# A change to a kernel

A Trainium2 kernel in raw Bass. Each change is traced through the code before it is run; then its result is given, and at the end why.

## The inputs

From the reference program:

~~~python
kernel_name = 'mk_decoder_preln_d2_seqx_r8_96b17c'
~~~

The reference program's inputs, by name, type and shape:

~~~text
x: float32 [4, 512, 128]
ctx_1024: float32 [4, 32, 128]
mask_1xSxS2_ff0: float32 [1, 512, 32]
mask_BxS2_bf0: bool [4, 32]
L0_attn_W_in: float32 [128, 4096]
L0_attn_b_in: float32 [4096]
L0_attn_W_out: float32 [1024, 128]
L0_attn_b_out: float32 [128]
L0_xattn_kernel_q: float32 [1, 1, 128, 128]
L0_xattn_kernel_k: float32 [1, 1, 128, 128]
L0_xattn_kernel_v: float32 [1, 1, 128, 128]
L0_xattn_bias_q: float32 [128]
L0_xattn_bias_k: float32 [128]
L0_xattn_bias_v: float32 [128]
L0_ffn_q_w: float32 [128, 128]
L0_ffn_q_b: float32 [128]
L0_ffn_k_w: float32 [128, 64]
L0_ffn_k_b: float32 [64]
L0_ffn_v_w: float32 [128, 64]
L0_ffn_v_b: float32 [64]
L0_ffn_o_w: float32 [128, 128]
L0_ffn_o_b: float32 [128]
L0_ffn_router_w: float32 [128, 8]
L0_ffn_router_b: float32 [8]
L0_ffn_w1: float32 [8, 128, 256]
L0_ffn_b1: float32 [8, 256]
L0_ffn_w2: float32 [8, 256, 128]
L0_ffn_b2: float32 [8, 128]
L1_attn_wq: float32 [128, 1024]
L1_attn_wk: float32 [128, 1024]
L1_attn_wv: float32 [128, 1024]
L1_attn_wo: float32 [1024, 128]
L1_attn_q_norm_w: float32 [1024]
L1_attn_k_norm_w: float32 [1024]
L1_xattn_Wq: float32 [128, 128]
L1_xattn_bq: float32 [128]
L1_xattn_Wkv: float32 [128, 256]
L1_xattn_bkv: float32 [256]
L1_xattn_Wout: float32 [128, 128]
L1_xattn_bout: float32 [128]
L1_ffn_w_gate: float32 [352, 128]
L1_ffn_w_up: float32 [352, 128]
L1_ffn_w_down: float32 [128, 352]
~~~

## The kernel

This version passes the check below. Parts that the changes do not touch are left out, as marked.

~~~python
from contextlib import ExitStack
import numpy as np
import concourse.bass as bass
from concourse import mybir
P = 128
B = 4
S = 512
QT = S // P
CK = 32
BANK = 512
BANKS = 8
H0, E0 = 16, 64
PAIRS = H0 // 2
UNITS = B * PAIRS
EPS0 = 1e-4
HC, KPH, HDC = 16, 4, 8
GROUPS = HC // 4
NE, FE = 8, 256
HD1 = 8
WINDOW = 16
NEG = -1e9
TILES1 = [(0, 128, 0, 0), (128, 112, 112, 1), (240, 112, 224, 1), (352, 112, 336, 1), (464, 48, 384, 2)]
HX, DX = 16, 8
FI = 352
FCH = [(0, 128), (128, 128), (256, 96)]
BLK = 16
ALU = mybir.AluOpType
ACT = mybir.ActivationFunctionType
AX = mybir.AxisListType
F32 = mybir.dt.float32
BF16 = mybir.dt.bfloat16
U32 = mybir.dt.uint32
U8 = mybir.dt.uint8
def constant_columns():
    cols = {}
    part = np.arange(P)
    cols["ident"] = np.eye(P)
    half = part // E0
    cols["pairsum"] = (half[:, None] == half[None, :]).astype(np.float32)
    cols["ones"] = np.ones((P, P))
    row, head = part % 32, part // 32
    term = row // KPH
    q_part = np.array([0, 0, 1, 0, 2, 1, 0, 0])[term]
    k_part = np.array([0, 1, 0, 2, 0, 1, 0, 0])[term]
    for name, which in (("q", q_part), ("k", k_part)):
        cols[f"{name}_less_high"] = -(which >= 1).astype(np.float32)[:, None]
        cols[f"{name}_less_mid"] = -(which == 2).astype(np.float32)[:, None]
    cols["head_rows"] = (head[:, None] == np.arange(4)[None, :]).astype(np.float32)
    cols["eps_w"] = np.full((P, 1), EPS0)
    cols["eps_ln"] = np.full((P, 1), 1e-5)
    cols["eps_rms"] = np.full((P, 1), 1e-6)
    cols["xhead"] = (part[:, None] // DX == np.arange(HX)[None, :]).astype(np.float32)
    vmask = np.zeros((P, 4, P))
    for g in range(4):
        vmask[:, g, :] = (part[None, :] // DX == (4 * g + head)[:, None])
    cols["vhead"] = vmask.reshape(P, -1)
    cols["turn"] = np.tile(np.arange(NE, 0, -1)[None, :], (P, 1))
    return cols
def window_bias():
    slopes = (2.0 ** (-8.0 / HD1)) ** np.arange(HD1)
    out = np.zeros((3, P, HD1, P), np.float32)
    for kind, off in enumerate((0, 16, 80)):
        rel = np.arange(P)[None, :] - off - np.arange(P)[:, None]
        for h in range(HD1):
            out[kind, :, h, :] = np.where((rel > 0) | (rel < -WINDOW), NEG, slopes[h] * rel)
    return out.transpose(1, 0, 2, 3).reshape(P, -1)
def constant_places():
    at, places = 0, {}
    for name, a in constant_columns().items():
        places[name] = (at, a.shape[1])
# ... lines 71 to 77 stand in the diff
    def project_queries(u):
        return [(("QA", u), 1, [("mq_scaled", 2 * u + 1), ("mq_squared", 2 * u + 1)]),
                (("QB", u), 1, [("mq_scaled", 2 * u + 2), ("mq_squared", 2 * u + 2)]),
                (("G", u), 1, [("g_sb", u + 1)])]
    def key_norms(u):
        return [(("k2", u), 1, [("k2_sb", u + 1)])]
    def weighted_values(u):
        return [(("PV", u), 1, [("h_done", u + 1)]), (("RS", u), 1, [("rs_log", u + 1)])]
    jobs += project_keys(0) + project_queries(0) + key_norms(0)
    for u in range(UNITS):
        jobs += [(("S", u, c), 1, [("guarded", 8 * u + c + 1)]) for c in range(8)]
        if u + 1 < UNITS:
            jobs += project_keys(u + 1)
        if u >= 1:
# ... lines 92 to 97 stand in the diff
        if p == 0 and 1 <= b < B:
            jobs += [(("ln", 1, b - 1), 1, [("xt_ready", B + b)])]
    jobs += weighted_values(UNITS - 1) + [(("out0", B - 1), 1, [("x_new", B)])]
    jobs += [(("tb", 1), 1, [("bias_cols", 2)]), (("xmask", 0), 1, [("mask_sb", 1)]), (("ctxT", 0), 1, [("ctxT_sb", 1)]),
             (("xk", 0), 1, [("xk_sb", 1)]), (("xv", 0), 1, [("xv_sum", 1)])]
    jobs += [(("ln", 1, B - 1), 1, [("xt_ready", 2 * B)])]
    jobs += [(("xq", b), 1, [("xq_sb", b + 1)]) for b in range(B)]
    jobs += [(("xs", b), 1, [("xs_relu", b + 1)]) for b in range(B)]
    jobs += [(("xo", b), 1, [("x_new", B + b + 1)]) for b in range(B)]
    jobs += [(("ln", 2, b), 1, [("xt_ready", 2 * B + b + 1)]) for b in range(B)]
    jobs += stage_c_jobs()
    jobs += stage_d_jobs()
    jobs += stage_e_jobs()
    jobs += stage_f_jobs()
    return jobs
def stage_c_jobs():
    jobs = [(("tb", 2), 1, [("expand_cols", 1)])]
    def prepare(w):
        value = [(("cV", w // GROUPS), 1, [("c_v", w // GROUPS + 1)])] if w % GROUPS == 0 else []
        return value + [(("cQ", w), 1, [("c_high", 2 * w + 1)]), (("cK", w), 1, [("c_high", 2 * w + 2)])]
    def maxima(w, i):
        return [(("cS", w, i), 2, [("c_max", 8 * w + i + 1)])]
    def turned_max(w):
        return [(("cM", w), 1, [("c_qm", w + 1)])]
    def back(w):
        b, g = divmod(w, GROUPS)
        return [(("cA", w), 1, [("c_ao", w + 1)])] + (
            [(("cT", b), 1, [("c_aot", b + 1)]), (("cO", b), 1, [("c_mla", b + 1)])] if g == GROUPS - 1 else [])
    last = B * GROUPS - 1
    jobs += prepare(0)
    for i in range(8):
        jobs += maxima(0, i)
    jobs += prepare(1) + turned_max(0)
    for w in range(last + 1):
        for i in range(8):
            if w < last:
                jobs += maxima(w + 1, i)
            jobs += [(("cP", w, i), 2, [("c_exp", 8 * w + i + 1)])]
        if w + 2 <= last:
            jobs += prepare(w + 2)
        if w < last:
            jobs += turned_max(w + 1)
        jobs += [(("cV4", w), 1, [("c_aos", w + 1)])]
        if w:
            jobs += back(w - 1)
    jobs += back(last)
    jobs += [(("rt", 0), 1, [("r_logits", 1)])]
    jobs += [(("gt", i), 1, [("gram_turned", i + 1)]) for i in range(4)]
    jobs += [(("gg", m), 1, [("gram", m + 1)]) for m in range(2)]
    jobs += [(("rc", b), 1, [("r_ct", b + 1)]) for b in range(B)]
    jobs += [(("h1", 0, c), 1, [("h1_ready", c + 1)]) for c in range(2)]
    for i in range(B * NE):
        if i + 1 < B * NE:
            jobs += [(("h1", i + 1, c), 1, [("h1_ready", 2 * (i + 1) + c + 1)]) for c in range(2)]
        if i % NE == 0:
            jobs += [(("b2", i // NE), 1, [("acc_set", i // NE + 1)])]
        jobs += [(("h2", i), 1, [("weighed", i + 1)])]
        b, e = divmod(i, NE)
        if b and e == 3:
            jobs += [(("ln", 3, b - 1), 1, [("xt_ready", 3 * B + b)])]
        if b and e == 5:
            jobs += norm_jobs(b - 1)
    jobs += [(("fW", i), 1, [("f_w", i + 1)]) for i in range(3)]
    return jobs
def norm_jobs(b):
    return [(("z", b, m), 1, [("zy", 2 * b + m + 1)]) for m in range(2)]
def stage_d_jobs():
    jobs = [(("yt", 0, m), 1, [("xqk", m + 1)]) for m in range(2)]
    steps = B * len(TILES1)
    def start(n):
        b, ti = divmod(n, len(TILES1))
        out = []
        if ti == 0:
            for h in range(HD1):
                out += [(("dQ", b, h), 1, [("d_q", HD1 * b + h + 1)]), (("dK", b, h), 1, [("d_k", HD1 * b + h + 1)])]
            if b + 1 < B:
                out += [(("yt", b + 1, m), 1, [("xqk", 2 * (b + 1) + m + 1)]) for m in range(2)]
        return out + [(("dS", n), 2, [("d_biased", n + 1)]), (("dV", n), 2, [("d_v", n + 1)])]
    def finish(n):
        out = [(("dY", n), 2, [("d_y", n + 1)])]
        b, ti = divmod(n, len(TILES1))
        return out + ([(("out1", b), 1, [("x_new", 3 * B + b + 1)])] if ti == len(TILES1) - 1 else [])
    jobs += start(0) + [(("ln", 3, B - 1), 1, [("xt_ready", 4 * B)])] + norm_jobs(B - 1) + start(1)
    for n in range(steps):
# ... lines 182 to 185 left out
        if n >= 8 and (n - 3) % len(TILES1) == 0:
            jobs += [(("ln", 4, n // len(TILES1) - 1), 1, [("xt_ready", 4 * B + n // len(TILES1))])]
        jobs += [(("dT", n), 2, [("d_pt", n + 1)])]
    return jobs + finish(steps - 1)
def stage_e_jobs():
    jobs = [(("eK", 0), 1, [("e_k", 1)])]
    jobs += [(("eV", b), 1, [("e_v4", b + 1)]) for b in range(B)]
    jobs += [(("ln", 4, B - 1), 1, [("xt_ready", 5 * B)])]
# ... lines 194 to 220 left out
    jobs = []
# ... lines 222 to 246 left out
def decoder_kernel(nc, a, out):
    places, n_consts = constant_places()
    placed = place_jobs(psum_jobs())
    with ExitStack() as ctx:
# ... lines 251 to 253 left out
        def sem(name):
            if name not in sems:
                sems[name] = ctx.enter_context(nc.semaphore(name))
            return sems[name]
# ... lines 258 to 458 left out
        for name in ("bv_in", "cols_in", "win_first_in", "out_done", "consts_in", "win_in", "rows_in",
                     "bcast_in", "xw_in", "identb_ready", "bias_cols", "ln_stats", "ln_log", "ln_rstd", "ln_y",
                     "xt_ready", "dve_chain", "mq_scaled", "mq_squared", "k_sb", "ksq", "v_sb", "g_sb",
                     "k2_sb", "guarded", "rooted", "logged", "w_ready", "w_paired", "w_summed", "rs_log",
                     "rs_inv", "gr", "h_done", "x_biased", "x_new", "mask_sb", "xk_sb", "xv_sum", "xv_sb",
# ... lines 464 to 472 left out
        def tensor_c(pe, begin, done, ln_turn):
# ... lines 474 to 479 left out
            def prepare(w):
                b, g = divmod(w, GROUPS)
                if g == 0:
                    pe.wait_ge(sem("xt_ready"), 2 * B + b + 1)
# ... lines 484 to 597 left out
            for i in range(B * NE):
# ... lines 599 to 614 left out
                if early(i, 3) is not None:
                    ln_turn(3, early(i, 3))
# ... lines 617 to 627 left out
        def scalar_c(act, rstd, xt_out):
# ... lines 629 to 686 left out
            for i in range(B * NE):
# ... lines 688 to 692 left out
                if early(i, 1) is not None:
                    act.preload_act_table_set("natural_log_exp_and_others")
                    rstd(3, early(i, 1))
                if early(i, 4) is not None:
                    xt_out(3, early(i, 4))
# ... lines 698 to 715 left out
        def vector_c(dve, link, stats, normalize):
# ... lines 717 to 827 left out
            for i in range(B * NE):
                b, e = divmod(i, NE)
                if early(i, 0) is not None:
                    stats(3, early(i, 0))
                if early(i, 2) is not None:
                    normalize(3, early(i, 2))
# ... lines 834 to 875 left out
        def norms(pe, begin, done, b):
            pe.wait_ge(sem("xt_ready"), 3 * B + b + 1)
# ... lines 878 to 883 left out
        def tensor_d(pe, begin, done, ln_turn):
# ... lines 885 to 934 left out
            ln_turn(3, B - 1)
            norms(pe, begin, done, B - 1)
            start(1)
            for n in range(STEPS1):
# ... lines 939 to 942 left out
                if turn_next(n) is not None:
                    ln_turn(4, turn_next(n))
# ... lines 945 to 957 left out
        def scalar_d(act, rstd, xt_out):
            act.preload_act_table_set("natural_log_exp_and_others")
            rstd(3, B - 1)
# ... lines 961 to 986 left out
            xt_out(3, B - 1)
# ... lines 988 to 990 left out
            for n in range(STEPS1):
                if n:
                    turned(n - 1)
                if stats_next(n - 1) is not None:
                    rstd(4, stats_next(n - 1))
# ... lines 996 to 999 left out
                if turn_next(n) is not None:
                    xt_out(4, turn_next(n))
# ... lines 1002 to 1011 left out
        def vector_d(dve, link, stats, normalize, add_to_stream):
            stats(3, B - 1)
# ... lines 1014 to 1060 left out
            normalize(3, B - 1)
# ... lines 1062 to 1064 left out
            for n in range(STEPS1):
                weights(n)
                if stats_next(n - 2) is not None:
                    normalize(4, stats_next(n - 2))
# ... lines 1069 to 1072 left out
                if stats_next(n) is not None:
                    stats(4, stats_next(n))
# ... lines 1075 to 1077 left out
        def tensor_e(pe, begin, done, ln_turn):
# ... lines 1079 to 1085 left out
            ln_turn(4, B - 1)
            for b in range(B):
                pe.wait_ge(sem("xt_ready"), 4 * B + b + 1)
# ... lines 1089 to 1139 left out
        def scalar_e(act, rstd, xt_out):
# ... lines 1141 to 1145 left out
            rstd(4, B - 1)
            xt_out(4, B - 1)
# ... lines 1148 to 1159 left out
            for n in range(STEPS + 3):
                b, t = divmod(n, QT)
                if t == 1 and b >= 2:
                    rstd(5, b - 2)
# ... lines 1164 to 1181 left out
        def vector_e(dve, link, stats, normalize, add_to_stream):
            stats(4, B - 1)
# ... lines 1184 to 1188 left out
            normalize(4, B - 1)
# ... lines 1190 to 1219 left out
            for n in range(STEPS + 2):
# ... lines 1221 to 1227 left out
                if b >= 2 and t == 0:
                    dve.wait_ge(sem("xb4"), b - 1)
                    add_to_stream(4, b - 2, ("eX", b - 2))
                    stats(5, b - 2)
                if b >= 2 and t == 1:
                    normalize(5, b - 2)
# ... lines 1234 to 1239 left out
            stats(5, B - 1)
# ... lines 1241 to 1247 left out
        def pool_e(pool):
            pool.wait_ge(sem("e_weights_in"), 16 * 6)
            def add_bias(b):
                pool.wait_ge(sem("ln_y"), 4 * B + b + 1)
                pool.tensor_tensor(X[:, b], X[:, b], EW["bias_out"].unsqueeze(1).to_broadcast([P, QT, P]),
                                   ALU.add).then_inc(sem("xb4"), 1)
            for b in range(B - 1):
                add_bias(b)
# ... lines 1256 to 1259 left out
            for n in range(STEPS + 2):
# ... lines 1261 to 1266 left out
                if n == 6:
                    add_bias(B - 1)
# ... lines 1269 to 1345 left out
        def scalar_f(act, rstd):
# ... lines 1347 to 1352 left out
            for n in range(STEPSF):
# ... lines 1354 to 1357 left out
                if n == 0:
                    act.preload_act_table_set("natural_log_exp_and_others")
                    rstd(5, B - 1)
# ... lines 1361 to 1372 left out
        def vector_f(dve, link, normalize):
# ... lines 1374 to 1378 left out
            for n in range(STEPSF):
                if n:
                    hidden(dve, link, n, add)
                if n == 1:
                    normalize(5, B - 1)
# ... lines 1384 to 1450 left out
                              ("bias_out", a["L1_xattn_bout"].partition_broadcast(P))):
                sp.dma_start(EW[name], src).then_inc(sem("e_weights_in"), 16)
            for b in range(B):
                sp.wait_ge(sem("x_final"), QT // 2 * (b + 1))
                sp.dma_start(out[b].rearrange("(t p) d -> p t d", p=P), X[:, b]).then_inc(sem("out_done"), 16)
            sp.wait_ge(sem("out_done"), 16 * B)
        @block.tensor
        def _(pe):
            order = iter(placed)
            def begin(key):
                assert next(order) == key, key
                for name, value in placed[key][3].items():
                    pe.wait_ge(sem(name), value)
                return bank(key)
            def done(mm, key):
                mm.then_inc(full_sem[placed[key][0]], 1)
            def transposes(key, src):
                o = begin(key)
                for t in range(QT):
                    mm = pe.transpose(o[:, t * P:(t + 1) * P], src[:, t, :], ident)
                done(mm, key)
            def ln_turn(k, b):
                pe.wait_ge(sem("ln_y"), k * B + b + 1)
                transposes(("ln", k, b), Y[:, b])
            def wpair(p, kind):
                return WKVG[:, kind, 2 * p:2 * p + 2, :].rearrange("p h e -> p (h e)")
            def project_keys(u):
                b, p = divmod(u, PAIRS)
                o = begin(("K", u))
                done(pe.matmul(o, wpair(p, 0), XT[:, b], start=True, stop=True), ("K", u))
                o = begin(("V", u))
                for kt in range(QT):
                    mm = pe.matmul(o[:, kt * P:(kt + 1) * P], XT[:, b, kt * P:(kt + 1) * P], wpair(p, 1),
                                   start=True, stop=True)
                done(mm, ("V", u))
            def project_queries(u):
                b, p = divmod(u, PAIRS)
                for hd, key in ((0, "QA"), (1, "QB")):
                    o = begin((key, u))
                    w = WQ[:, 2 * p + hd].rearrange("p a e -> p (a e)")
                    done(pe.matmul(o, w, XT[:, b], start=True, stop=True), (key, u))
                o = begin(("G", u))
                done(pe.matmul(o, wpair(p, 2), XT[:, b], start=True, stop=True), ("G", u))
            def key_norms(u):
                o = begin(("k2", u))
                pe.wait_ge(sem("ksq"), 2 * u + 2)
                for kt in range(QT):
                    mm = pe.matmul(o[:, kt * P:(kt + 1) * P], KSQ[:, kt * P:(kt + 1) * P], const("pairsum"),
                                   start=True, stop=True)
                done(mm, ("k2", u))
            def scores(u):
                pe.wait_ge(sem("mq_scaled"), 2 * u + 2)
                pe.wait_ge(sem("mq_squared"), 2 * u + 2)
                pe.wait_ge(sem("k_sb"), 2 * u + 2)
                for c in range(8):
                    hd, kt = divmod(c, QT)
                    o = begin(("S", u, c))
                    done(pe.matmul(o, SK[:, hd, kt * P:(kt + 1) * P], MQ[:, hd, :], start=True, stop=True),
                         ("S", u, c))
            def weighted_values(u):
                pe.wait_ge(sem("w_ready"), 2 * u + 2)
                pe.wait_ge(sem("v_sb"), u + 1)
                o = begin(("PV", u))
                for kt in range(QT):
                    for hd in range(2):
                        mm = pe.matmul(o[hd * 64:hd * 64 + 64, :], VA[:, u % 3, kt, hd * 64:hd * 64 + 64],
                                       D[:, u % 2, hd, kt, :], start=kt == 0, stop=kt == QT - 1)
                done(mm, ("PV", u))
                pe.wait_ge(sem("w_summed"), 2 * u + 2)
                o = begin(("RS", u))
                for hd in range(2):
                    mm = pe.matmul(o[hd * 64:hd * 64 + 64, :], const("ones")[:, 0:64], WSUM[:, u % 2, hd, :],
                                   start=True, stop=True)
                done(mm, ("RS", u))
            def project_out(b):
                pe.wait_ge(sem("h_done"), (b + 1) * PAIRS)
                o = begin(("out0", b))
                for t in range(QT):
                    for p in range(PAIRS):
                        mm = pe.matmul(o[:, t * P:(t + 1) * P], HT[:, b % 2, p, t * P:(t + 1) * P], Wout[:, p, :],
# ... lines 1531 to 1538 stand in the diff
            pe.wait_ge(sem("win_first_in"), 16 * 5)
            pe.wait_ge(sem("xt_ready"), 1)
            project_keys(0)
            project_queries(0)
            key_norms(0)
            for u in range(UNITS):
                scores(u)
                if u == 0:
                    pe.wait_ge(sem("win_in"), 16 * 5)
                if u + 1 < UNITS:
                    project_keys(u + 1)
                if u >= 1:
                    weighted_values(u - 1)
# ... lines 1552 to 1557 stand in the diff
                    project_out((u - 2) // PAIRS)
                if added(u, 2) is not None:
                    ln_turn(1, added(u, 2))
            weighted_values(UNITS - 1)
            project_out(B - 1)
            pe.wait_ge(sem("cols_in"), 16 * len(NCOL))
            o = begin(("tb", 1))
            done(pe.transpose(o[:, 0:N_COLS], NROW[0:N_COLS, :], ident[0:N_COLS, 0:N_COLS]), ("tb", 1))
            pe.wait_ge(sem("xw_in"), 16 * 9)
            transposes(("xmask", 0), MSK)
            o = begin(("ctxT", 0))
            done(pe.transpose(o[:, 0:P], CTX[:], ident), ("ctxT", 0))
            pe.wait_ge(sem("ctxT_sb"), 1)
            o = begin(("xk", 0))
            done(pe.matmul(o[:, 0:P], XK[:, 1, :], CTXT[:], start=True, stop=True), ("xk", 0))
            o = begin(("xv", 0))
            done(pe.matmul(o[:, 0:P], CTXT[:], XK[:, 2, :], start=True, stop=True), ("xv", 0))
            ln_turn(1, B - 1)
            for b in range(B):
                pe.wait_ge(sem("xt_ready"), B + b + 1)
                o = begin(("xq", b))
                done(pe.matmul(o, XK[:, 0, :], XT[:, b], start=True, stop=True), ("xq", b))
            pe.wait_ge(sem("xk_sb"), 1)
            for b in range(B):
                pe.wait_ge(sem("xq_sb"), b + 1)
                o = begin(("xs", b))
                done(pe.matmul(o[b * CK:(b + 1) * CK, :], xkT[:, b * CK:(b + 1) * CK], xqT[:, b],
                               start=True, stop=True), ("xs", b))
            pe.wait_ge(sem("xv_sb"), 1)
            for b in range(B):
                pe.wait_ge(sem("logits"), b + 1)
                o = begin(("xo", b))
                r = slice(b * CK, (b + 1) * CK)
                for t in range(QT):
                    mm = pe.matmul(o[:, t * P:(t + 1) * P], LT[r, b, t * P:(t + 1) * P], xv[r, :],
                                   start=True, stop=True)
                done(mm, ("xo", b))
            for b in range(B):
                ln_turn(2, b)
            tensor_c(pe, begin, done, ln_turn)
            tensor_d(pe, begin, done, ln_turn)
            tensor_e(pe, begin, done, ln_turn)
            tensor_f(pe, begin, done)
        @block.scalar
        def _(act):
            def rstd(k, b, eps="eps_ln"):
                act.wait_ge(sem("ln_stats"), k * B + b + 1)
                act.activation(RSTD[:, b, 0], MV[:, b, :, 1], ACT.Ln, bias=const(eps)).then_inc(sem("ln_log"), 1)
                act.wait_ge(sem("ln_log"), k * B + b + 1)
                act.activation(RSTD[:, b, 1], RSTD[:, b, 0], ACT.Exp, scale=-0.5).then_inc(sem("ln_rstd"), 1)
            def xt_out(k, b):
                full(act, ("ln", k, b))
                act.copy(XT[:, b], bank(("ln", k, b))).then_inc(sem("xt_ready"), 1)
            def squares(u):
                p = u % PAIRS
                for hd, key in ((0, "QA"), (1, "QB")):
                    full(act, (key, u))
                    r = slice(64, 128) if hd == 0 else slice(0, 64)
                    c = 4 * (2 * p + hd)
                    act.activation(MQ[r, hd, :], bank((key, u))[r, :], ACT.Square,
                                   bias=BT0[r, c:c + 1]).then_inc(sem("mq_squared"), 1)
            def root(u, hd):
                act.wait_ge(sem("guarded"), 8 * u + 4 * hd + 4)
                d = D[:, u % 2, hd].rearrange("p k q -> p (k q)")
                act.activation(d, d, ACT.Sqrt).then_inc(sem("rooted"), 1)
            def weights(u):
                act.preload_act_table_set("natural_log_exp_and_others")
                for hd in range(2):
                    d = D[:, u % 2, hd].rearrange("p k q -> p (k q)")
                    act.wait_ge(sem("rooted"), 2 * u + hd + 1)
                    act.activation(d, d, ACT.Ln, bias=const("eps_w")).then_inc(sem("logged"), 1)
                    if hd == 0 and u >= 1:
                        row_sums(u - 1)
                    if hd == 0 and u + 1 < UNITS:
                        squares(u + 1)
                for hd in range(2):
                    d = D[:, u % 2, hd].rearrange("p k q -> p (k q)")
                    act.wait_ge(sem("logged"), 2 * u + hd + 1)
                    act.activation(d, d, ACT.Exp, scale=-2.0).then_inc(sem("w_ready"), 1)
            def row_sums(u):
                full(act, ("RS", u))
                if u >= 1:
                    act.wait_ge(sem("rs_inv"), u)
                act.activation(LR, bank(("RS", u)), ACT.Ln, bias=const("eps_w")).then_inc(sem("rs_log"), 1)
                act.wait_ge(sem("rs_log"), u + 1)
                if u >= 1:
                    act.wait_ge(sem("gr"), u)
# ... lines 1645 to 1660 stand in the diff
                    xt_out(1, added(u, 2))
            row_sums(UNITS - 1)
            full(act, ("xmask", 0))
            act.wait_ge(sem("h_done"), UNITS)
            act.copy(MT, bank(("xmask", 0))).then_inc(sem("mask_sb"), 1)
            full(act, ("ctxT", 0))
            act.copy(CTXT[:], bank(("ctxT", 0))[:, 0:P]).then_inc(sem("ctxT_sb"), 1)
            full(act, ("xk", 0))
            act.wait_ge(sem("bias_cols"), 2)
            c = NCOL["L0_xattn_bias_k"]
            act.activation(xkT, bank(("xk", 0))[:, 0:P], ACT.Relu, bias=BN[:, c:c + 1]).then_inc(sem("xk_sb"), 1)
            rstd(1, B - 1)
            xt_out(1, B - 1)
            c = NCOL["L0_xattn_bias_q"]
            for b in range(B):
                full(act, ("xq", b))
                act.activation(xqT[:, b], bank(("xq", b)), ACT.Relu, bias=BN[:, c:c + 1]).then_inc(sem("xq_sb"), 1)
            for b in range(B):
                full(act, ("xs", b))
                r = slice(b * CK, (b + 1) * CK)
                act.activation(LT[r, b], bank(("xs", b))[r, :], ACT.Relu,
                               scale=float(1 / np.sqrt(P))).then_inc(sem("xs_relu"), 1)
            for b in range(B):
                rstd(2, b)
            for b in range(B):
                xt_out(2, b)
            scalar_c(act, rstd, xt_out)
            scalar_d(act, rstd, xt_out)
            scalar_e(act, rstd, xt_out)
            scalar_f(act, rstd)
        @block.vector
        def _(dve):
            steps = [0]
            def link(ins):
                steps[0] += 1
                ins.then_inc(sem("dve_chain"), 1)
                dve.wait_ge(sem("dve_chain"), steps[0])
            def stats(k, b):
                if k:
                    dve.wait_ge(sem("x_new"), (k - 1) * B + b + 1)
                else:
                    dve.wait_ge(sem(f"x_in{b}"), 16)
                for t in range(QT):
                    ins = dve.bn_stats(STAT[:, b, t, :], X[:, b, t, :])
                link(ins)
                for t in range(QT):
                    ins = dve.bn_aggr(MV[:, b, t, :], STAT[:, b, t, :])
                ins.then_inc(sem("ln_stats"), 1)
            def normalize(k, b):
                dve.wait_ge(sem("ln_rstd"), k * B + b + 1)
                dve.wait_ge(sem("ln_stats"), k * B + b + 1)
                for t in range(QT):
# ... lines 1713 to 1724 stand in the diff
                for hd in range(2):
                    r = slice(hd * 64, hd * 64 + 64)
                    c = 4 * (2 * p + hd) + 1
                    dve.tensor_scalar(SK[r, hd, :], bank(("K", u))[r, :], BT0[r, c:c + 1], None,
                                      ALU.add).then_inc(sem("k_sb"), 1)
                dve.wait_ge(sem("k_sb"), 2 * u + 2)
                for hd in range(2):
                    r = slice(hd * 64, hd * 64 + 64)
                    dve.tensor_tensor(KSQ[r, :], SK[r, hd, :], SK[r, hd, :], ALU.mult).then_inc(sem("ksq"), 1)
                full(dve, ("V", u))
                dve.tensor_tensor(VA[:, u % 3], bank(("V", u)).rearrange("p (k e) -> p k e", k=QT),
                                  BV[:, 2 * p:2 * p + 2, :].rearrange("p h e -> p (h e)").unsqueeze(1)
                                  .to_broadcast([P, QT, P]), ALU.add).then_inc(sem("v_sb"), 1)
            def evacuate_queries(u):
                p = u % PAIRS
                for hd, key in ((0, "QA"), (1, "QB")):
                    full(dve, (key, u))
                    r = slice(hd * 64, hd * 64 + 64)
                    c = 4 * (2 * p + hd)
                    dve.tensor_scalar(MQ[r, hd, :], bank((key, u))[r, :], BT0[r, c:c + 1], -2.0,
                                      ALU.add, ALU.mult).then_inc(sem("mq_scaled"), 1)
            def evacuate_gates(u):
                p = u % PAIRS
                full(dve, ("G", u))
                if u >= 3:
                    dve.wait_ge(sem("gr"), u - 2)
                dve.tensor_scalar(GA[:, u % 3, :], bank(("G", u)), BGP[:, p:p + 1], None, ALU.add
                                  ).then_inc(sem("g_sb"), 1)
            def key_norms(u):
                full(dve, ("k2", u))
                dve.tensor_copy(K2[:, u % 2], bank(("k2", u)).rearrange("p (k h e) -> p k h e", k=QT, h=2)[:, :, :, 0]
                                ).then_inc(sem("k2_sb"), 1)
            def guard(u, c):
                hd, kt = divmod(c, QT)
                if c == 0:
                    dve.wait_ge(sem("k2_sb"), u + 1)
                full(dve, ("S", u, c))
                dve.tensor_scalar(D[:, u % 2, hd, kt, :], bank(("S", u, c)), K2[:, u % 2, kt, hd:hd + 1], 1e-30,
                                  ALU.add, ALU.max).then_inc(sem("guarded"), 1)
            def gated(u):
                full(dve, ("PV", u))
                dve.wait_ge(sem("gr"), u + 1)
                b, p = divmod(u, PAIRS)
                dve.tensor_tensor(HT[:, b % 2, p, :], bank(("PV", u)), GR, ALU.mult).then_inc(sem("h_done"), 1)
            def add_to_stream(k, b, key):
# ... lines 1770 to 1776 stand in the diff
            dve.tensor_copy(BT0[:], bank(("tb", 0))[:, 0:64]).then_inc(sem("bias_cols"), 1)
            dve.wait_ge(sem("bias_cols"), 1)
            kinds = BT0[:].rearrange("p (q h k) -> p h k q", h=2, k=4)
            for hd in range(2):
                r = slice(hd * 64, hd * 64 + 64)
                dve.tensor_copy(BGP[r, :], kinds[r, hd, 3, :])
            dve.memset(SK[64:128, 0, :], 1.0)
            dve.memset(SK[0:64, 1, :], 1.0)
            dve.wait_ge(sem("bias_cols"), 1)
            dve.wait_ge(sem("bv_in"), 16)
            evacuate_keys(0)
            evacuate_queries(0)
            evacuate_gates(0)
            key_norms(0)
            for u in range(UNITS):
                for c in range(4):
                    if c == 0 and u >= 2:
                        full(dve, ("RS", u - 2))
                    guard(u, c)
                for c in range(4, 8):
                    guard(u, c)
                if u + 1 < UNITS:
                    evacuate_keys(u + 1)
                    evacuate_queries(u + 1)
                if u >= 1:
                    gated(u - 1)
# ... lines 1803 to 1808 stand in the diff
                        dve.wait_ge(sem("x_biased"), B)
                    add_to_stream(0, b, ("out0", b))
                    stats(1, b)
                if added(u, 1) is not None:
                    normalize(1, added(u, 1))
            gated(UNITS - 1)
            add_to_stream(0, B - 1, ("out0", B - 1))
            full(dve, ("tb", 1))
            dve.tensor_copy(BN[:, 0:N_COLS], bank(("tb", 1))[:, 0:N_COLS]).then_inc(sem("bias_cols"), 1)
            stats(1, B - 1)
            normalize(1, B - 1)
            expand_weights(dve, link)
            full(dve, ("xv", 0))
            dve.tensor_tensor(xtmp, bank(("xv", 0))[:, 0:P], BXV[:], ALU.add).then_inc(sem("xv_sum"), 1)
            dve.wait_ge(sem("xv_sum"), 1)
            dve.tensor_scalar(xv, xtmp, 0.0, None, ALU.max).then_inc(sem("xv_sb"), 1)
            dve.wait_ge(sem("mask_sb"), 1)
            for b in range(B):
                r = slice(b * CK, (b + 1) * CK)
                dve.wait_ge(sem("xs_relu"), b + 1)
                dve.tensor_tensor(LT[r, b], LT[r, b], MT[r, :], ALU.add).then_inc(sem("logits"), 1)
            for b in range(B):
                full(dve, ("xo", b))
                dve.scalar_tensor_tensor(out=X[:, b], in0=bank(("xo", b)).rearrange("p (t d) -> p t d", t=QT),
                                         scalar=0.0, in1=X[:, b], op0=ALU.max, op1=ALU.add
                                         ).then_inc(sem("x_new"), 1)
                stats(2, b)
            for b in range(B):
                normalize(2, b)
            vector_c(dve, link, stats, normalize)
            vector_d(dve, link, stats, normalize, add_to_stream)
            vector_e(dve, link, stats, normalize, add_to_stream)
            vector_f(dve, link, normalize)
        @block.gpsimd
        def _(pool):
            pool.memset(QKROW[:], 0.0).then_inc(sem("row_set"), 1)
            pool.wait_ge(sem("row_set"), 1)
            pool.memset(QKROW[:, GROUPS:].rearrange("o g (j r) -> o (g j) r", r=32)[:, :, 24:27], 1.0
                        ).then_inc(sem("row_set"), 1)
            def sum_weights(u):
                for hd in range(2):
                    n = 2 * u + hd
                    pool.wait_ge(sem("w_ready"), n + 1)
                    if n:
                        pool.wait_ge(sem("w_summed"), n)
                    pool.tensor_tensor(WPAIR, D[:, u % 2, hd, 0:2], D[:, u % 2, hd, 2:4], ALU.add
                                       ).then_inc(sem("w_paired"), 1)
                    pool.wait_ge(sem("w_paired"), n + 1)
                    if u >= 2:
                        full(pool, ("RS", u - 2))
                    pool.tensor_tensor(WSUM[:, u % 2, hd], WPAIR[:, 0], WPAIR[:, 1], ALU.add).then_inc(sem("w_summed"), 1)
            def scale_gates(u):
                pool.wait_ge(sem("rs_inv"), u + 1)
                pool.wait_ge(sem("g_sb"), u + 1)
                if u >= 1:
# ... lines 1864 to 1878 stand in the diff
                pool.memset(t, 0.0).then_inc(sem("c_init"), 1)
            pool_c(pool)
            pool_e(pool)
def kernel(**inputs):
    import numpy as _np
    import concourse.bacc as _bacc
    from concourse import mybir as _mybir
    from concourse.bass_utils import run_bass_kernel_spmd as _run
    nc = _bacc.Bacc("TRN2", target_bir_lowering=False, num_devices=1)
    given = dict(inputs)
    given["consts"] = _np.concatenate([c.astype(_np.float32) for c in constant_columns().values()], axis=1)
    given["window_bias"] = window_bias()
    arrays, aps = {}, {}
    for name, value in given.items():
        v = _np.ascontiguousarray(value)
        arrays[f"in_{name}_dram"] = v
        aps[name] = nc.dram_tensor(f"in_{name}_dram", v.shape, _mybir.dt.from_np(v.dtype), kind="ExternalInput").ap()
    result = nc.dram_tensor("out_0_dram", (B, S, P), _mybir.dt.float32, kind="ExternalOutput").ap()
    decoder_kernel(nc, aps, result)
    r = _run(nc, [arrays], core_ids=[0])
    return r.results[0]["out_0_dram"]
~~~

## The check

Each version is built for the chip and then run in the instruction-level simulator with its race detector on. The run must end, and the outputs must be finite and agree with the reference within bounds. A version can fail by a data race, a semaphore race, a deadlock, NaN or inf, wrong values, a read of memory that it has not written, or a refusal by the build. The simulator fills memory that was never written with NaN and refuses most reads of bytes that still belong to an earlier tile.

## Change 1, to the kernel above

~~~diff
--- before.py
+++ after.py
@@ -71,7 +71,7 @@
         at += a.shape[1]
     return places, at
 def psum_jobs():
-    jobs = [(("ln", 0, b), 1, [("xt_ready", b + 1)]) for b in range(B)]
+    jobs = [(("ln", 0, 0), 1, [("xt_ready", 1)])]
     jobs += [(("tb", 0), 1, [("bias_cols", 1)])]
     def project_keys(u):
         return [(("K", u), 1, [("k_sb", 2 * u + 2)]), (("V", u), 1, [("v_sb", u + 1)])]
@@ -92,6 +92,8 @@
             jobs += weighted_values(u - 1)
         if u + 1 < UNITS:
             jobs += project_queries(u + 1) + key_norms(u + 1)
+        if u + 1 < B:
+            jobs += [(("ln", 0, u + 1), 1, [("xt_ready", u + 2)])]
         if u >= 2 and (u - 2) % PAIRS == PAIRS - 1:
             jobs += [(("out0", (u - 2) // PAIRS), 1, [("x_new", (u - 2) // PAIRS + 1)])]
         b, p = divmod(u - 3, PAIRS)
@@ -1531,8 +1533,7 @@
                                        start=p == 0, stop=p == PAIRS - 1)
                 done(mm, ("out0", b))
             pe.wait_ge(sem("consts_in"), 16)
-            for b in range(B):
-                ln_turn(0, b)
+            ln_turn(0, 0)
             pe.wait_ge(sem("rows_in"), 16 * 2)
             o = begin(("tb", 0))
             done(pe.transpose(o[:, 0:64], BROW[:], ident[0:64, 0:64]), ("tb", 0))
@@ -1552,6 +1553,8 @@
                 if u + 1 < UNITS:
                     project_queries(u + 1)
                     key_norms(u + 1)
+                if u + 1 < B:
+                    ln_turn(0, u + 1)
                 if u == 2:
                     pe.wait_ge(sem("bcast_in"), 32)
                 if u >= 2 and (u - 2) % PAIRS == PAIRS - 1:
@@ -1645,16 +1648,18 @@
                 act.activation(RR, LR, ACT.Exp, scale=-1.0).then_inc(sem("rs_inv"), 1)
             act.wait_ge(sem("consts_in"), 16)
             act.preload_act_table_set("natural_log_exp_and_others")
-            for b in range(B):
-                rstd(0, b)
-            for b in range(B):
-                xt_out(0, b)
+            rstd(0, 0)
+            xt_out(0, 0)
             act.wait_ge(sem("bias_cols"), 1)
             squares(0)
             for u in range(UNITS):
                 root(u, 0)
                 root(u, 1)
                 weights(u)
+                if u + 1 < B:
+                    rstd(0, u + 1)
+                if 1 <= u < B:
+                    xt_out(0, u)
                 if added(u, 1) is not None:
                     rstd(1, added(u, 1))
                 if added(u, 2) is not None:
@@ -1713,12 +1718,6 @@
                     ins = dve.tensor_scalar(Y[:, b, t, :], X[:, b, t, :], MV[:, b, t, 0:1],
                                             RSTD[:, b, 1, t:t + 1], ALU.subtract, ALU.mult)
                 ins.then_inc(sem("ln_y"), 1)
-            def layernorm(k):
-                for b in range(B):
-                    stats(k, b)
-                    if b:
-                        normalize(k, b - 1)
-                normalize(k, B - 1)
             def evacuate_keys(u):
                 p = u % PAIRS
                 full(dve, ("K", u))
@@ -1770,7 +1769,8 @@
                 full(dve, key)
                 dve.tensor_tensor(X[:, b], X[:, b], bank(key).rearrange("p (t d) -> p t d", t=QT),
                                   ALU.add).then_inc(sem("x_new"), 1)
-            layernorm(0)
+            stats(0, 0)
+            normalize(0, 0)
             dve.wait_ge(sem("consts_in"), 16)
             dve.tensor_copy(identb[:], ident).then_inc(sem("identb_ready"), 1)
             full(dve, ("tb", 0))
@@ -1803,6 +1803,10 @@
                 if u + 1 < UNITS:
                     evacuate_gates(u + 1)
                     key_norms(u + 1)
+                if u + 1 < B:
+                    stats(0, u + 1)
+                if 1 <= u < B:
+                    normalize(0, u)
                 if u >= 2 and (u - 2) % PAIRS == PAIRS - 1:
                     b = (u - 2) // PAIRS
                     if b == 0:
@@ -1864,15 +1868,16 @@
                     pool.wait_ge(sem("h_done"), u)
                 pool.tensor_tensor(GR, GA[:, u % 3, :], RR, ALU.mult).then_inc(sem("gr"), 1)
             pool.wait_ge(sem("bcast_in"), 32)
-            for b in range(B):
+            def add_bias(b):
                 pool.wait_ge(sem("ln_y"), b + 1)
                 pool.tensor_tensor(X[:, b], X[:, b], Bout[:].unsqueeze(1).to_broadcast([P, QT, P]),
                                    ALU.add).then_inc(sem("x_biased"), 1)
-            pool.wait_ge(sem("x_biased"), B)
             for u in range(UNITS):
                 if u >= 1:
                     scale_gates(u - 1)
                 sum_weights(u)
+                if u < B:
+                    add_bias(u)
             scale_gates(UNITS - 1)
             full(pool, ("out0", B - 1))
             for t in (WX, VC, AOT, TMX):
~~~

### Trace

**Step 1. The hunks in order.**
- `psum_jobs` head: four `("ln", 0, b)` jobs become one, `("ln", 0, 0)`, freed by `xt_ready` 1.
- `psum_jobs` loop: `("ln", 0, u + 1)` is added for u = 0..2, freed by `xt_ready` u+2, after the query and key-norm jobs of u+1. It takes one PSUM bank per job.
- Tensor prologue: the loop of `ln_turn(0, b)` becomes `ln_turn(0, 0)`.
- Tensor loop: `ln_turn(0, u + 1)` for u = 0..2, after `key_norms(u + 1)`. Reads Y, waits on `ln_y`.
- Scalar: only `rstd(0, 0)` and `xt_out(0, 0)` up front. In the loop come `rstd(0, u + 1)` for u = 0..2 and `xt_out(0, u)` for u = 1..3. Touches RSTD, XT, `ln_log`, `ln_rstd`, `xt_ready`.
- Vector: `layernorm` is removed.
- Vector prologue: `stats(0, 0)` and `normalize(0, 0)`.
- Vector loop: `stats(0, u + 1)` for u = 0..2 and `normalize(0, u)` for u = 1..3, after the gates and key norms. Touches STAT, MV, Y, `dve_chain`, `ln_stats`, `ln_y`.
- Pool: the bias loop becomes `add_bias(u)` for u = 0..3 after `sum_weights(u)`. The pool's own wait `x_biased` ≥ B is removed. Touches X.

**Step 2. Job order against tensor order.** `begin` asserts `next(order) == key`. In the list for u = 0: S(0, 0..7), K1, V1, QA1, QB1, G1, k2(1), ln(0,1). The tensor code for u = 0 runs `scores(0)`, `project_keys(1)`, `project_queries(1)`, `key_norms(1)`, `ln_turn(0, 1)`. At u = 2 both have ln(0,3) after k2(3). At u = 3 both conditions `u + 1 < B` are false. The out0 job at u = 9 also follows in both. The assertion holds.

**Step 3. Prologue values.** Vector: `stats(0, 0)` waits on `x_in0` and brings `ln_stats` to 1. `normalize(0, 0)` waits for `ln_rstd` ≥ 1 and `ln_stats` ≥ 1. Scalar `rstd(0, 0)` waits for `ln_stats` ≥ 1, then raises `ln_log` and `ln_rstd` to 1. Vector then raises `ln_y` to 1. Tensor `ln_turn(0, 0)` waits for `ln_y` ≥ 1 and transposes. Scalar `xt_out(0, 0)` brings `xt_ready` to 1. Tensor passes its `xt_ready` ≥ 1 wait. Nothing in this chain is circular.

**Step 4. Does the scalar side of the new turns line up?** `rstd(0, 1)` at scalar trip 0 needs `ln_stats` ≥ 2. Vector trip 0 executes `stats(0, 1)`, which gives 2. Its own position follows `guard(0, c)` and the evacuations for unit 1, all fed by tensor work issued before `ln_turn(0, 1)`. So scalar reaches `ln_rstd` = 2, and that link is satisfied.

**Step 5. Who supplies `ln_y` = 2?** The tensor trip u = 0 ends with `ln_turn(0, u + 1)`, that is `ln_turn(0, 1)`. Its first line is `pe.wait_ge(sem("ln_y"), k * B + b + 1)` = 0·4 + 1 + 1 = 2. The only increment of `ln_y` in the printed code is in `normalize`: `ins.then_inc(sem("ln_y"), 1)`. After the prologue the count is 1. Vector trip 0 tests `if 1 <= u < B`, false at u = 0, so no normalize happens there. The second increment is `normalize(0, 1)`, in vector trip u = 1.

**Step 6. What stands before `normalize(0, 1)` on the vector queue?** Trip 1 begins with `guard(1, 0)`. Its line `full(dve, ("S", u, c))` needs the score bank of ("S", 1, 0), and the following `tensor_scalar` reads it. All eight guards, then `evacuate_keys(2)`, `evacuate_queries(2)`, `gated(0)`, `evacuate_gates(2)`, `key_norms(2)` and `stats(0, 2)` precede the normalize. The wait sits in the vector's own stream, and the Trainium skill gives VectorE a strict FIFO queue, so the normalize cannot overtake the blocked guard.

**Step 7. Who writes ("S", 1, 0)?** Only `scores(1)` in tensor trip u = 1. That call comes after the whole of trip 0, `ln_turn(0, 1)` included. Could tensor issue the scores ahead of the wait? The Trainium skill states that MATMULs start and complete in program order, and that only LDWEIGHTS is pulled ahead. The job order has ln(0,1) before S(1, 0) too. So the cycle is: tensor waits for `ln_y` = 2; vector, which would give it, waits for the matmul of S(1, 0); tensor issues that matmul only after the wait.

**Step 8. Could another engine break the cycle?** The body of `full` is left out, but its use with `mm.then_inc(full_sem[...])` in `done` makes it a wait on tensor completions. An earlier completion in the same bank cannot stand for S(1, 0), since the bank's contents would then be wrong. Scalar trip 0 finishes `rstd(0, 1)`, skips `xt_out`, and stops in `root(1, 0)` on `guarded` ≥ 12, which the blocked guards owe. Pool can finish trip 0: `sum_weights(0)` depends on `w_ready` from scalar trip 0 and `add_bias(0)` needs `ln_y` ≥ 1. In trip 1 `scale_gates(0)` needs `rs_inv` ≥ 1, which scalar gives in `weights(1)`, after `root(1, 0)`. No engine adds to `ln_y`.

**Step 9. Remaining places, briefly.** Pool bias on X[:, 0] follows `ln_y` ≥ 1, and `normalize` is the last reader of that slice before it, with `stats` complete behind `link`. The removed pool wait leaves vector's `dve.wait_ge(sem("x_biased"), B)` before the first `add_to_stream`, so that ordering stays on the consumer. X[:, 1] statistics read a different slice from `add_bias(0)`. `stats(0, u + 1)` and the bias use per-b slices of X, STAT and MV, with unchanged operand shapes. XT[:, 1] is first needed by `project_keys(8)`; no direct wait is printed, and the route through bank reuse depends on the omitted `place_jobs`, but execution never gets that far.

**Step 10. Weighing.** No race or unwritten read shows in the prologue or trip 0, whose waits match their producers. The cycle of steps 5 to 7 needs no particular timing: it closes on every schedule, at the first new turn. The forecast is a hang, with tensor on `ln_y` ≥ 2 and vector on the score bank of unit 1.

Verdict before the run: it deadlocks (chance of passing: 2 in 100).

### Result

The version deadlocked.

~~~text
DeadlockException: Deadlock detected!
simulate(): machine quiescent with 29 timeline(s) still parked — deadlock:
  core 0 I-11803: parked on SemWait { wait: SyncWait { sync_type: semaphore, id: 223, ant_name: Some("rs_inv"), wait_mode: sem_ge_imm, wait_value: Some(1), wait_reg: None }, receive_overhead_ns: 8 }
  core 0 I-149: parked on SemWait { wait: SyncWait { sync_type: semaphore, id: 214, ant_name: Some("g_sb"), wait_mode: sem_ge_imm, wait_value: Some(32), wait_reg: None }, receive_overhead_ns: 0 }
  core 0 I-247: parked on SemWait { wait: SyncWait { sync_type: semaphore, id: 206, ant_name: Some("ln_y"), wait_mode: sem_ge_imm, wait_value: Some(2), wait_reg: None }, receive_overhead_ns: 12 }
  core 0 I-6096: parked on SemWait { wait: SyncWait { sync_type: semaphore, id: 216, ant_name: Some("guarded"), wait_mode: sem_ge_imm, wait_value: Some(12), wait_reg: None }, receive_overhead_ns: 8 }
[cut]
~~~

## Trying a fix

Steps 5 to 8 found these waits: `ln_y` ≥ 2 (I-247) is tensor's wait in `ln_turn(0, 1)`, `guarded` ≥ 12 (I-6096) is scalar's in `root(1, 0)`, and `rs_inv` ≥ 1 is pool's in `scale_gates(0)`. The turn must move to trip u, where `normalize(0, u)` and `xt_out(0, u)` already stand.

~~~diff
--- before.py
+++ after.py
@@ -93,6 +93,6 @@
         if u + 1 < UNITS:
             jobs += project_queries(u + 1) + key_norms(u + 1)
-        if u + 1 < B:
-            jobs += [(("ln", 0, u + 1), 1, [("xt_ready", u + 2)])]
+        if 1 <= u < B:
+            jobs += [(("ln", 0, u), 1, [("xt_ready", u + 1)])]
         if u >= 2 and (u - 2) % PAIRS == PAIRS - 1:
             jobs += [(("out0", (u - 2) // PAIRS), 1, [("x_new", (u - 2) // PAIRS + 1)])]
@@ -1554,6 +1554,6 @@
                     project_queries(u + 1)
                     key_norms(u + 1)
-                if u + 1 < B:
-                    ln_turn(0, u + 1)
+                if 1 <= u < B:
+                    ln_turn(0, u)
                 if u == 2:
                     pe.wait_ge(sem("bcast_in"), 32)
~~~

Tensor now reaches `ln_turn(0, u)` after issuing everything that vector needs before `normalize(0, u)`, whose `ln_rstd` comes from scalar trip u - 1. `xt_out(0, u)` then frees the bank without needing unit u + 1. The job list moves alike, so the assertion in `begin` holds. The remaining risk is the left-out `place_jobs`: XT[:, 1] likely relies on bank reuse before `project_keys(8)`, but six trips of jobs lie between, so the ordering probably holds. Chance of passing: 88 in 100.

The patched version passed the check.

The pass confirms the moved turn and the matching job order. Two phrases before the run were loose. Scalar reaches `xt_out(0, u)` only after `squares(u + 1)` in `weights(u)`, so it does need the query matmuls of unit u + 1; tensor issues them in trip u before the turn, so no cycle arises. Between the turn in trip 1 and `project_keys(8)` in trip 7 lie five whole trips, 2 to 6. It does not show that bank reuse alone orders XT[:, 1] before `project_keys(8)`, which the forecast guesses from the left-out `place_jobs`, and the patched version was not run on a chip. The patch cures the fault and keeps the spreading: it gives up only tensor's turn in trips 0 to 2, now in trips 1 to 3. No other printed place needs mending.

## Why change 1 failed

An engine that waits in its own stream must not owe, later in that stream, work that the producer needs before its increment. The rule comes from the code's waits, plus the Trainium skill's in-order VectorE queue and matmuls. Before the change the up-front `layernorm(0)` gave all four `ln_y` increments before any guard. A chip would hang too, since the cycle needs no timing (not run).

The trace in hindsight. Steps 5 to 7 decided it, and they hold. Steps 8 and 9 rested on left-out lines, the body of `full` and `place_jobs`. The hang bears out the reading of `full`.

To carry over. When up-front work is spread over a loop on several engines, write down for each new wait the trip in which the producing engine issues the increment, and check that nothing before it there needs what the waiting engine issues later.
